# A change to a kernel

A Trainium2 kernel in raw Bass. Each change is traced through the code before it is run; then its result is given, and at the end why.

## The inputs

From the reference program:

~~~python
kernel_name = 'mk_gnn_preln_d1_gnn_r16_8da1f6'
~~~

The reference program's inputs, by name, type and shape:

~~~text
x: float32 [6250, 64]
src: int32 [206250]
dst: int32 [206250]
edge_attr_64: float32 [206250, 64]
L0_gnn_enc_node_w: float32 [64, 64]
L0_gnn_enc_node_b: float32 [64]
L0_gnn_enc_edge_w: float32 [64, 64]
L0_gnn_enc_edge_b: float32 [64]
L0_gnn_ln_g: float32 [4, 64]
L0_gnn_ln_b: float32 [4, 64]
L0_gnn_mlp1_w: float32 [4, 64, 128]
L0_gnn_mlp1_b: float32 [4, 128]
L0_gnn_mlp_ln_g: float32 [4, 128]
L0_gnn_mlp_ln_b: float32 [4, 128]
L0_gnn_mlp2_w: float32 [4, 128, 64]
L0_gnn_mlp2_b: float32 [4, 64]
L0_gnn_t: float32 [4]
~~~

## The kernel

This version passes the check below. Parts that the changes do not touch are left out, as marked.

~~~python
from contextlib import ExitStack
import numpy as np
import concourse.bass as bass
from concourse import mybir
from concourse.alu_op_type import AluOpType as ALU
FP32 = mybir.dt.float32
BF16 = mybir.dt.bfloat16
I32 = mybir.dt.int32
ACT = mybir.ActivationFunctionType
AX = mybir.AxisListType
EPS_MSG = 1e-07
LN_EPS = 1e-05
NEG = -3.0e38
RSQRT_SEED = 0x5F3759DF
OVER = (36, 21, 20, 19, 18, 18, 17, 17, 16, 16, 16, 15, 15, 15, 15, 14, 14, 14, 14, 13, 13, 13, 13,
        12, 12, 12, 12, 12, 11, 11, 11, 11, 11, 10, 10, 10, 10, 9, 9, 9, 9, 8, 8, 8, 7, 7, 6, 6, 5)
EDGES = (64,) + (54,) * 2 + (52,) * 2 + (50,) * 4 + (48,) * 8 + (46,) * 8 + (44,) * 10 + (42,) * 14
SCATTERED = 14
EP_SLICES, EP_SLOTS = 3, 24
RING, GB_BLOCKS = 60, 6
class Shapes:
    def __init__(self, nodes, edges, layers):
        self.N, self.E, self.L = nodes, edges, layers
        self.mid = edges // 2
        self.b_tile = (self.mid - 64) // 128
        self.tiles = (-(-self.mid // 128), -(-edges // 128) - self.b_tile)
        self.blocks = -(-(max(self.tiles) + 1) // 8) * 2
        self.NT = 4 * self.blocks
        self.pairs = -(-(nodes // 2 + 60) // 128)
        self.NP = 128 * self.pairs
        self.ns_hi = nodes // 2 + 40
        self.ns_lo = nodes - self.ns_hi
        self.front = self.NP - self.ns_lo
        assert self.ns_lo >= 128 * (self.pairs - 1) and self.ns_hi + self.NP < nodes + 128
        self.RP = 2 * self.NP + 128
        self.ND = -(-nodes // 128)
        self.NN = 128 * self.ND
        assert self.ND == len(OVER) == len(EDGES) == 2 * self.pairs - 1
        self.singles = 23
        self.groups = [(b, 1) for b in range(self.singles)]
        self.groups += [(b, 2) for b in range(self.singles, self.ND, 2)]
        self.G = len(self.groups)
        self.ones = [sum(n for _, n in self.groups[:s]) for s in range(self.G + 1)]
        assert self.ones[-1] == self.ND and self.G == 36
        self.turn = self.ND // 2
        ends = [d // 2 if d % 2 else self.ND - 1 - d // 2 for d in range(self.ND)]
        self.sorted = ends[self.turn:] + ends[:self.turn]
        self.place = [self.sorted.index(b) for b in range(self.ND)]
        self.V = [OVER[b] for b in self.sorted]
        self.K = [EDGES[b] for b in self.sorted]
        self.S = [self.G + v for v in self.V]
        self.SP = max(self.S)
        self.voff = [sum(self.V[:d]) for d in range(self.ND + 1)]
        self.units = [(0,)] + [(d, d + 1) for d in range(1, self.ND, 2)]
        self.where = {d: (u, i) for u, ds in enumerate(self.units) for i, d in enumerate(ds)}
        self.RT = self.NN + 1
        self.TC = -(--(-edges // 128) // 127)
        self.CH = 128 * self.TC
        self.NC = -(-edges // 512)
        self.SB = -(-(edges + 64) // 2048)
        self.ring = RING
        self.gb_at, self.gb_after, end = [], {}, 0
        for d, v in enumerate(self.V):
            at = end if end + v <= self.ring else 0
            end = at + v
            held = [e for e in range(d) if max(at, self.gb_at[e]) < min(end, self.gb_at[e] + self.V[e])]
            self.gb_at.append(at)
            self.gb_after[d] = max(held + [d - GB_BLOCKS, -1])
            if d:
                self.gb_after[d] = max(self.gb_after[d], self.gb_after[d - 1])
        edges_of = [self.groups[s][0] for s in range(0, self.G, 8)] + [self.ND]
        self.parts = list(zip(edges_of, edges_of[1:]))
        self.at = [128 * sum(self.S[:d]) for d in range(self.ND + 1)]
        self.put = self.place[-SCATTERED:]
        rest = self.place[:-SCATTERED]
        self.matched = [(rest[0],)] + list(zip(rest[1::2], rest[2::2]))
        assert SCATTERED % 2 == 0 and len({self.K[d] for d in self.put}) == 1
PACK = {}
# ... lines 79 to 83 left out
PACK_COLS = _at
CONST = {}
# ... lines 86 to 92 left out
CONST_COLS = _at
KEEP_COLS = CONST["wn"][0]
class Count:
    def __init__(self, sem):
        self.sem, self.n = sem, 0
    def __call__(self, ins, by=1):
        ins.then_inc(self.sem, by)
        self.n += by
        return self.n
class Landed:
    def __init__(self, sem):
        self.sem, self.n = sem, 0
    def __call__(self, ins):
        ins.then_inc(self.sem, 16)
        self.n += 16
        return self.sem, self.n
def scratch(nc, S, T):
    def dram(name, shape, dt=FP32):
        T[name] = nc.dram_tensor(name, shape, dt, kind="Internal").ap()
# ... lines 112 to 122 left out
def build(nc, S, T):
    PE, VE, AE, GP, SP = nc.tensor, nc.vector, nc.scalar, nc.gpsimd, nc.sync
    ND, G = S.ND, S.G
    top = ExitStack()
    def sb(name, shape, dt=FP32, ctx=None):
        return (ctx or top).enter_context(nc.sbuf_tensor(name, shape, dt))
    with top:
        sems = [top.enter_context(nc.semaphore(f"m{i}")) for i in range(56)]
        assert [s.num for s in sems] == list(range(sems[0].num, sems[0].num + len(sems)))
# ... lines 132 to 137 left out
        def fresh():
            return Count(pe_s), Count(ve_s), Count(ae_s)
        def clear_all():
            nc.all_engine_barrier()
            GP.dma_reset(range(gq_s[0].num, gq_s[-1].num + 1))
            GP.sem_clear(range(sems[0].num, sems[-1].num + 1))
            nc.all_engine_barrier()
        def vwait(value):
            VE.wait_ge(ve_s, value)
        def awaits(engine, *tokens):
            for token in tokens:
                engine.wait_ge(*token)
        bank = [top.enter_context(nc.psum_tensor(f"bank{i}", [128, 512], FP32)) for i in range(8)]
# ... lines 151 to 159 left out
        srt = sb("srt_t", [128, ND, 4])
# ... lines 161 to 193 left out
        def straight(steps):
            while True:
                try:
                    next(steps)
                except StopIteration as e:
                    return e.value
# ... lines 200 to 237 left out
            def load(b):
                if b >= 4:
                    SP.wait_ge(pe_s, k_enc[b - 4])
                ea_at[b] = ea_l[b % 4](SP.dma_start(
                    ea[:, b % 4, :], T["ea2"][:, 1024 * b:1024 * b + 1024]))
# ... lines 243 to 270 left out
        def prepare():
            P, V, A = fresh()
            W = S.CH + 128
            with ExitStack() as pc:
# ... lines 275 to 301 left out
                one = sb("one", [128, 128], FP32, pc)
# ... lines 303 to 307 left out
                ni = sb("ni", [128, 3, ND], I32, pc)
# ... lines 309 to 311 left out
                tmp = sb("tmp", [128, ND], FP32, pc)
# ... lines 313 to 337 left out
                def variances(i):
                    g, n = groups[i]
                    PE.wait_ge(ae_s, k_q[i])
                    for q in range(n):
                        j = g + q
                        k_v[i] = P(PE.matmul(bank[7][:, 2 * j:2 * j + 2],
                                             sq[:, i % 2, 128 * q:128 * q + 128], c["ms"],
                                             start=True, stop=True))
                def encode(i):
                    g, n = groups[i]
                    if i >= 2:
                        PE.wait_ge(ve_s, k_m[i - 2])
                    for j in range(g, g + n):
                        k_p[i] = P(PE.matmul(
                            bank[5 + i % 2][:, 128 * (j - g):128 * (j - g) + 128],
                            xr[:, 128 * j:128 * j + 128], c["wn"], start=True, stop=True))
# ... lines 354 to 368 left out
                begun = [0]
                def encode_to(step):
                    while begun[0] <= step:
                        next(encoding)
                        begun[0] += 1
# ... lines 374 to 391 left out
                def fetch_rows(d):
                    if d >= 4:
                        GP.wait_ge(ve_s, k_row[d - 4])
                    row_at[d] = rw_l[d % 4](GP.indirect_dma_start(
                        rw[:, d % 4, :], None, T["dch"],
                        bass.IndirectOffsetOnAxis(ap=ni[:, 0, d:d + 1], axis=0)))
# ... lines 398 to 429 left out
                N = S.CH + 64
                def as_far_back(r, to):
                    a = 64 - r if r % 2 == 0 else 63 - r
                    return V(VE.tensor_tensor(to, key[:, 0, 64:64 + N],
                                              key[:, r % 2, a:a + N], ALU.is_equal))
# ... lines 435 to 493 left out
                V(VE.tensor_tensor(nb[:, :], c["bn"], be, ALU.add))
                VE.wait_ge(pe_s, k_v[len(groups) - 1])
                k = V(VE.tensor_scalar(mu[:, 0, :], bank[7][:, 0:n2], LN_EPS, None, ALU.add))
                k = straight(rsqrt_steps(V, mu[:, 0, :], mu[:, 1, :], mu[:, 2, :], mu[:, 3, :],
                                         mui[:, :], k))
                vwait(k)
                for i, (g, n) in enumerate(groups):
# ... lines 501 to 503 left out
                    k_m[i] = V(VE.tensor_tensor(
# ... lines 505 to 507 left out
                        ALU.mult))
                vwait(k_m[len(groups) - 1])
                k_zo = V(VE.tensor_tensor(zo[:, :, :], zs[:, :, :], nb[:, None, :].broadcast_to(
                    [128, S.pairs, 128]), ALU.add))
# ... lines 512 to 529 left out
                NB = 64 * ND
# ... lines 531 to 588 left out
                vwait(k)
                VE.wait_ge(ae_s, k_b[len(k_b) - 1])
                k = V(VE.tensor_tensor(scan, scan, before, ALU.add))
                vwait(k)
                k = V(VE.tensor_tensor(scan, scan, flat, ALU.mult))
                vwait(k)
                k = V(VE.tensor_reduce(rank, scan.rearrange("p (b d) -> p d b", b=64),
                                       AX.X, ALU.add))
                vwait(k)
                q = V(VE.tensor_copy(ni[:, 0, :], rank))
                vwait(k)
                k_back = V(VE.tensor_scalar(rl, rank, 128.0 * (ND // 2) - 0.5, None, ALU.is_gt))
                vwait(q)
                k = V(VE.tensor_scalar(ni[:, 1, :], ni[:, 0, :], 7, None, ALU.logical_shift_right))
                vwait(k)
                k = V(VE.tensor_scalar(cf, ni[:, 1, :], -512.0, 128.0 * (2 * ND - 3), ALU.mult,
                                       ALU.add))
                q = V(VE.scalar_tensor_tensor(tmp[:, :], ni[:, 1, :], 128.0, rank, ALU.mult,
                                              ALU.add))
                vwait(max(k, k_back))
                k = V(VE.tensor_tensor(cf, cf, rl, ALU.mult))
                vwait(max(k, q))
                k = V(VE.scalar_tensor_tensor(tmp[:, :], tmp[:, :], 128.0, cf, ALU.add, ALU.add))
                vwait(k)
                k = V(VE.tensor_scalar(cf, tmp[:, :], 128.0 * S.turn - 0.5, -128.0 * ND,
                                       ALU.is_gt, ALU.mult))
                vwait(k)
                V(VE.scalar_tensor_tensor(ni[:, 2, :], tmp[:, :], 128.0 * (ND - S.turn), cf,
                                          ALU.add, ALU.add))
                for i, v in enumerate((rp, deg, nodes, ov)):
                    k = V(VE.tensor_copy(node4[:, :, i], v))
                GP.wait_ge(ve_s, k)
                for d in range(ND):
                    srt_at = srt_l(GP.indirect_dma_start(
                        T["srt"], bass.IndirectOffsetOnAxis(ap=ni[:, 2, d:d + 1], axis=0),
                        node4[:, d, :], None))
                awaits(AE, srt_at)
                got_r = r_l(AE.dma_start(srt[:, :, :], T["srt"].rearrange("(d p) c -> p d c",
                                                                          p=128)))
                awaits(VE, got_r, got_t)
                k = None
                for i, (a, b, op) in enumerate(((srt[:, :, 3], c["most_v"], ALU.is_gt),
                                                (srt[:, :, 1], c["most_k"], ALU.is_gt),
                                                (srt[:, :, 1], c["real"], ALU.is_lt))):
                    if k:
                        vwait(k)
                    k = V(VE.tensor_tensor(tmp[:, :], a, b, op))
                    vwait(k)
                    k = V(VE.tensor_reduce(bad[:, 1 + i:2 + i], tmp[:, :], AX.X, ALU.max))
                vwait(k)
                k = V(VE.tensor_scalar(tmp[:, 0:S.L], tin[:, :], 0.0, None, ALU.is_le))
                vwait(k)
                k = V(VE.tensor_reduce(bad[:, 4:5], tmp[:, 0:S.L], AX.X, ALU.max))
# ... lines 642 to 652 left out
        def sorted_path():
            with ExitStack() as fc:
                z = sb("z", [128, S.pairs, 128], FP32, fc)
                npd = sb("npd", [128, ND], FP32, fc)
                wri = sb("wri", [128, ND], I32, fc)
                dci = sb("dci", [128, ND], I32, fc)
                outi = sb("outi", [128, ND], I32, fc)
                ovi = sb("ovi", [128, S.voff[-1]], I32, fc)
                with ExitStack() as yc:
                    lay(z, npd, wri, dci, outi, ovi, yc)
                h = sb("h", [128, S.pairs, 128], FP32, fc)
                VE.memset(h[:, :, :], 0.0).then_inc(e_s, 1)
                VE.wait_ge(e_s, 1)
                VE.sem_clear(e_s)
                xb = [sb(f"xb{i}", [128, 64 * max(S.S[i::2])], FP32, fc) for i in (0, 1)]
                gb = sb("gb", [128, 64 * S.ring], FP32, fc)
                mx = sb("mx", [128, 64 * -(-S.SP // 2)], FP32, fc)
                cm = sb("cm", [128, 2, 2, 64], FP32, fc)
                ds = sb("ds", [128, 2, 2, 128], FP32, fc)
                nt = sb("nt", [128, 1], FP32, fc)
                zb = sb("zb", [128, 2, 2, 160], FP32, fc)
                zr = sb("zr", [128, 2, 2, 64], FP32, fc)
                oh2 = sb("oh_layers", [128, 2, 128 * S.ones[-1]], BF16, fc)
                layer_args = (oh2, z, h, npd, wri, dci, outi, ovi, xb, gb, mx, cm, ds, nt,
                              zb, zr)
                ep = sb("ep_layers", [128, EP_SLICES, EP_SLOTS, 128], FP32, fc)
                layer_args += (ep,)
                landed = {
                    "pack": Landed(pk_s), "oh": [Landed(s) for s in st_s[2:4]],
                    "zp": [Landed(s) for s in ld_s[0:len(S.parts)]],
                    "gb": [Landed(s) for s in (*gq_s[0:2], *gq_s[4:6], *gq_s[10:12])],
                    "rows": [Landed(s) for s in gq_s[2:4]], "xg": [Landed(s) for s in gq_s[6:8]],
                    "x": [Landed(s) for s in gq_s[8:10]]}
                link = {n: {} for n in ("x_free", "oh_free", "x", "oh", "rows")}
                counts = fresh()
                for number in range(S.L):
                    layer(number, layer_args, counts, landed, link)
        def lay(z, npd, wri, dci, outi, ovi, yc):
            P, V, A = fresh()
            units = S.matched
            last = len(units) - 1
            K = [S.K[ds[0]] for ds in units]
            M = [S.S[ds[0]] for ds in units]
            KP, MP = ([len(ds) * v[u] for u, ds in enumerate(units)] for v in (K, M))
# ... lines 697 to 704 left out
            WIDE = 102
# ... lines 706 to 772 left out
            def fill(work, to, *waits):
                m = n_fill[0]
                n_fill[0] += 1
                if m >= 4:
                    PE.wait_ge(ae_s, k["ev"][m - 4])
                q, src = work(bank[4 + m % 4])
                q = P(q)
                AE.wait_ge(pe_s, q)
                for w in waits:
                    AE.wait_ge(*w)
                k["ev"][m] = A(AE.copy(to, src(bank[4 + m % 4])))
                return q, k["ev"][m]
# ... lines 785 to 807 left out
                    def work(b):
                        return (PE.transpose(b[0:KP[u], 0:128], kc[:, c, 0:KP[u]], ident),
                                lambda b: b[0:KP[u], 0:128])
                    k["turned"], k["kct"][u] = fill(work, to, *last_use)
            def turn_edges(u):
                awaits(PE, at["edge"][u])
                rows = edge[:, u % 2, 0:64 * KP[u]].rearrange("p (k f) -> p k f", f=64)
                for f in range(0, 64, 4):
                    def work(b):
                        for j in range(4):
                            q = PE.transpose(b[0:KP[u], 128 * j:128 * j + 128],
                                             rows[:, :, f + j], ident)
                        return q, lambda b: b[0:KP[u], :].rearrange("p (f d) -> p f d", f=4)
                    w = [(pe_s, k["spread"][u - 1])] if u else []
                    _, k["byk"] = fill(work, byk3[0:KP[u], f:f + 4, :], *w)
                    yield
# ... lines 824 to 828 left out
                def slots(i):
                    a, g = starts[i], n_hot[0]
                    n = min(5, 128 - a)
                    n_hot[0] += 1
                    if g >= 3:
                        VE.wait_ge(pe_s, k["put"][g - 3])
                    k["hot"][g] = V(VE.tensor_tensor(
                        hot[0:kp, g % 3, 0:n, 0:mp],
                        iota1[0:kp, None, 0:mp].broadcast_to([kp, n, mp]),
                        kct[0:kp, a:a + n][:, :, None].broadcast_to([kp, n, mp]), ALU.is_equal))
# ... lines 839 to 848 left out
                    def work(b):
                        for j in range(n):
                            at_d = 65 * (a + j)
                            q = PE.matmul(b[0:mp, WIDE * j:WIDE * j + WIDE],
                                          hot[0:kp, g % 3, j, 0:mp],
                                          byk[0:kp, at_d:at_d + WIDE], start=True, stop=True)
                        return q, lambda b: b[0:mp, 0:WIDE * n].rearrange(
                            "p (d f) -> p d f", d=n)[:, :, 0:65]
# ... lines 857 to 872 left out
                    def work(b):
                        for j in range(m):
                            q = PE.transpose(b[:, mp * j:mp * j + mp], bys[0:mp, :, f + j],
                                             ident[0:mp, 0:mp])
                        return q, lambda b: b[:, 0:mp * m].rearrange("p (f s) -> p f s", f=m)
# ... lines 878 to 885 left out
            def rows(d, own):
# ... lines 887 to 889 left out
                if n >= 2:
                    VE.wait_ge(pe_s, k["turn"][n - 2])
                q = V(VE.tensor_tensor(lcf[:, r, :], own[:, 0:G], base, ALU.subtract))
                k["split", d] = V(VE.tensor_copy(ovi[:, S.voff[d]:S.voff[d + 1]],
                                                 own[:, G:S.S[d]]))
                PE.wait_ge(ve_s, q)
                if n >= 2:
                    PE.wait_ge(ae_s, k["row"][n - 2])
                k["turn"][n] = P(PE.transpose(bank[r][0:G, 0:128], lcf[:, r, :], ident))
                AE.wait_ge(pe_s, k["turn"][n])
                if n >= 2:
                    awaits(AE, at["row"][n - 2])
                k["row"][n] = A(AE.copy(rowt[0:G, r, :], bank[r][0:G, 0:128]))
                SP.wait_ge(ae_s, k["row"][n])
                if n >= 2:
                    awaits(SP, at["cb"][n - 2])
                    SP.wait_ge(ve_s, k["eq"][n - 2])
                at["row"][n] = row_l[r](SP.dma_start(T["rowc"][r], rowt[0:G, r, :]))
                awaits(SP, at["row"][n])
                at["cb"][n] = cb_l[r](SP.dma_start(cb[:, r, :], T["rowc"][r:r + 1].rearrange(
                    "o s i -> o (s i)").broadcast_to([128, 128 * G])))
# ... lines 911 to 949 left out
            def fetch_half(j, h):
                if j:
                    awaits(GP, at["sc"][j - 1, h])
                d, start = S.put[j], (rpi, rph)[h]
                at["prows"][j, h] = pe_l[h](GP.indirect_dma_start(
                    prows[:, h, :], None, T["enc"],
                    bass.IndirectOffsetOnAxis(ap=start[:, d:d + 1], axis=0)))
            def fetch_slots(j):
                d = S.put[j]
                u, i = S.where[d]
                if j >= 2:
                    GP.wait_ge(ve_s, k["ptg"][j - 2])
                at["pcm"][j] = pcm_l[j % 2](GP.indirect_dma_start(
                    pcm[:, j % 2, :], None, T["slotd"],
                    bass.IndirectOffsetOnAxis(ap=rpi[:, d:d + 1], axis=0)))
                at["z"] = zg_l(GP.indirect_dma_start(
                    z[:, u, 64 * i:64 * i + 64], None, T["zraw"],
                    bass.IndirectOffsetOnAxis(ap=dci[:, d:d + 1], axis=0)))
# ... lines 968 to 1015 left out
            def pick(j):
# ... lines 1017 to 1035 left out
                k["pick"][j] = q
            def two_to_one(many, few):
                done = object()
                while True:
                    left = [next(steps, done) for steps in (many, many, few)].count(done)
                    if left == 3:
                        return
                    for _ in range(3 - left):
                        yield
            scatters = scattering()
            each = -(-SCATTERED * KS // (2 * len(units)))
            def scatter(n):
                for _ in range(n):
                    next(scatters, None)
# ... lines 1050 to 1058 left out
            def make():
                owed[0] += share
                while owed[0] >= 1:
                    owed[0] -= 1
                    next(making, None)
            for u in range(len(units)):
# ... lines 1065 to 1080 left out
                n_put += put
                share = 1.1 * (len(eights) * (len(units[u]) + put) + 9 * put + 1) / steps
            for _ in making:
                pass
            for _ in scatters:
                pass
            assert n_put == SCATTERED
            awaits(SP, *(at["cell"][u] for u in (last - 1, last)), *at["oh"].values(), at["z"],
                   *(at["sc"][SCATTERED - 1, h] for h in (0, 1)))
            vwait(V.n)
            clear_all()
        def layer(number, args, counts, landed, link):
            (oh, z, h, npd, wri, dci, outi, ovi, xb, gb, mx, cm, ds, nt, zb, zr,
             ep) = args
            final = number == S.L - 1
            if number == 0:
                AE.preload_act_table_set("natural_log_exp_and_others")
            P, V, A = counts
            n_gp = 5
            xg = zr if final else None
            gps = bank[0:5]
            both, NA, NB = bank[5], bank[6][:, 0:256], bank[6][:, 256:512]
            top_x = bank[7][:, 0:128].rearrange("p (a f) -> p a f", a=2)
            pk_l, ohl_l, zp_l, ga_l, zs_l, xg_l, xl_l = (
                landed[n] for n in ("pack", "oh", "zp", "gb", "rows", "xg", "x"))
            from_rows, to_rows = T[f"ztab{number % 2}"], T[f"ztab{(number + 1) % 2}"]
            k = {n: {} for n in ("add", "pass", "over", "topx", "sub", "exp", "mul", "sums",
                                 "fold", "cm", "node")}
            at = {n: {} for n in ("x", "oh", "g", "xg")}
            def x_of(d, a, b):
                return xb[d % 2][:, 64 * a:64 * b]
            def slices(d):
                n = -(-S.S[d] // EP_SLOTS)
                w = 4 * -(-S.S[d] // (4 * n))
                return [(a, min(S.S[d], a + w)) for a in range(0, S.S[d], w)]
            ring_of, ring_user = {}, []
            def ring(d, i):
                if (d, i) not in ring_of:
                    ring_of[d, i] = len(ring_user)
                    ring_user.append((d, i))
                return ring_of[d, i] % EP_SLICES
            def load_x(d):
                if d % 2 in link["x_free"]:
                    SP.wait_ge(ve_s, link["x_free"][d % 2])
                return xl_l[d % 2](SP.dma_start(
                    x_of(d, 0, S.S[d]), T["ecell"][S.at[d]:S.at[d + 1], :].rearrange(
                        "(p s) f -> p (s f)", p=128)))
            def load_oh(d):
                if d % 2 in link["oh_free"]:
                    SP.wait_ge(pe_s, link["oh_free"][d % 2])
                return ohl_l[d % 2](SP.dma_start(oh[:, d % 2, :], T["ohd"][d]))
            def gathers(d):
                if S.gb_after[d] >= 0:
                    GP.wait_ge(ve_s, k["over"][S.gb_after[d]])
                for v in range(S.V[d]):
                    i, c = S.voff[d] + v, 64 * (S.gb_at[d] + v)
                    at["g"][d] = ga_l[d % GB_BLOCKS](GP.indirect_dma_start(
                        gb[:, c:c + 64], None, from_rows,
                        bass.IndirectOffsetOnAxis(ap=ovi[:, i:i + 1], axis=0)))
            def passes(d, j):
# ... lines 1141 to 1146 left out
                for s in range(8 * j, min(G, 8 * j + 8)):
                    b0, n = S.groups[s]
                    for b in range(b0, b0 + n):
                        at_oh = 128 * (S.ones[s] + b - b0)
                        for part in range(3):
                            q = PE.matmul(
                                gps[j % n_gp][:, 64 * (s % 8):64 * (s % 8) + 64],
                                oh[:, d % 2, at_oh:at_oh + 128],
                                zp[:, b, 64 * part:64 * part + 64],
                                start=(b == b0 and part == 0),
                                stop=(b == b0 + n - 1 and part == 2), skip_group_check=True)
                k["pass"][d, j] = link["oh_free"][d % 2] = P(q)
            before_pass = {}
            def add(d, j):
                if j == 0:
                    awaits(VE, at["x"][d])
                VE.wait_ge(pe_s, k["pass"][d, j])
                lo, hi = 8 * j, min(G, 8 * j + 8)
                x = x_of(d, lo, hi)
                k["add"][d] = V(VE.tensor_tensor(x, gps[j % n_gp][:, 0:64 * (hi - lo)], x,
                                                 ALU.add))
                nxt = (d, j + n_gp) if j + n_gp < JS else (d + 1, j % n_gp)
                before_pass[nxt] = k["add"][d]
            JS = -(-G // 8)
            def over(d):
                awaits(VE, at["g"][d])
                x = x_of(d, G, S.S[d])
                k["over"][d] = V(VE.tensor_tensor(x, gb[:, 64 * S.gb_at[d]:64 * (S.gb_at[d] + S.V[d])], x, ALU.add))
            def most(d):
                vwait(max(k["over"][d], k["add"][d]))
                top = mx[:, 64 * (d % 2):64 * (d % 2) + 64]
                if d >= 2:
                    VE.wait_ge(ae_s, k["cm"][d - 2])
                q = V(VE.tensor_reduce(top, x_of(d, 0, S.S[d]).rearrange(
                    "p (s f) -> p f s", f=64), AX.X, ALU.max))
                yield
                vwait(q)
                q = k["topx"][d] = V(VE.tensor_scalar(top_x[:, d % 2, :], top, 0.0,
                                                      None, ALU.max))
                u, i = S.where[d]
                AE.wait_ge(ve_s, q)
                if u >= 2:
                    AE.wait_ge(ve_s, k["node", "den"][u - 2])
                q = A(AE.activation(cm[:, u % 2, i, :], top, ACT.Relu))
                AE.wait_ge(ae_s, q)
                q = A(AE.activation(cm[:, u % 2, i, :], cm[:, u % 2, i, :], ACT.Exp,
                                    scale=nt[:, 0:1]))
                AE.wait_ge(ae_s, q)
                k["cm"][d] = A(AE.activation(cm[:, u % 2, i, :], cm[:, u % 2, i, :],
                                             ACT.Identity, scale=npd[:, d:d + 1]))
            def sub(d, i):
                a, b = slices(d)[i]
                r = ring(d, i)
                n = ring_of[d, i]
                if n >= EP_SLICES:
                    VE.wait_ge(pe_s, k["sums"][ring_user[n - EP_SLICES]])
                vwait(k["topx"][d])
                k["sub"][d, i] = V(VE.scalar_tensor_tensor(
                    ep[:, r, 0:b - a, 64:128],
                    x_of(d, a, b).rearrange("p (s f) -> p s f", f=64), 0.0,
                    top_x[:, d % 2, :][:, None, :].broadcast_to([128, b - a, 64]),
                    ALU.max, ALU.subtract))
                AE.wait_ge(ve_s, k["sub"][d, i])
                k["exp"][d, i] = A(AE.activation(ep[:, r, 0:b - a, 0:64],
                                                 ep[:, r, 0:b - a, 64:128], ACT.Exp,
                                                 scale=tcol))
            def mul(d, i):
                a, b = slices(d)[i]
                r = ring(d, i)
                VE.wait_ge(ae_s, k["exp"][d, i])
                k["mul"][d, i] = link["x_free"][d % 2] = V(VE.scalar_tensor_tensor(
                    ep[:, r, 0:b - a, 64:128],
                    x_of(d, a, b).rearrange("p (s f) -> p s f", f=64), 0.0,
                    ep[:, r, 0:b - a, 0:64], ALU.max, ALU.mult))
                PE.wait_ge(ve_s, k["mul"][d, i])
                if i == 0 and d:
                    PE.wait_ge(ve_s, k["fold"][d - 1])
                rows = ep[:, r, :, :].rearrange("p s f -> p (s f)")
                for c in range(a, b, 4):
                    w = 128 * min(4, b - c)
                    q = PE.matmul(both[:, 0:w], ident, rows[:, 128 * (c - a):128 * (c - a) + w],
                                  start=(c == 0), stop=(c + 4 >= S.S[d]),
                                  skip_group_check=True)
                k["sums"][d, i] = P(q)
            def fold(d):
                u, i = S.where[d]
                VE.wait_ge(pe_s, k["sums"][d, len(slices(d)) - 1])
                if u >= 2:
                    vwait(k["node", "den"][u - 2])
                k["fold"][d] = V(VE.tensor_reduce(
                    ds[:, u % 2, i, :], both[:, :].rearrange("p (g c) -> p c g", g=4),
                    AX.X, ALU.add))
            k["node", "den"], k["node", "z"], k["node", "out"] = {}, {}, {}
            k["node", "rows"] = {}
            zs_at = {}
            def node_unit(u):
                blocks = S.units[u]
                D, Q = ds[:, u % 2, :, 0:64], ds[:, u % 2, :, 64:128]
# ... lines 1245 to 1314 left out
                if u % 2 in link["rows"]:
                    awaits(VE, link["rows"][u % 2])
                vwait(q)
                to = zb[:, r, :, 0:64]
# ... lines 1319 to 1349 left out
            def store_rows(u):
                GP.wait_ge(ae_s, k["node", "rows"][u])
                for i, d in enumerate(S.units[u]):
                    zs_at[u] = link["rows"][u % 2] = zs_l[u % 2](GP.indirect_dma_start(
                        to_rows, bass.IndirectOffsetOnAxis(ap=wri[:, d:d + 1], axis=0),
                        zb[:, u % 2, i, :], None))
            now = {"unit": None, "part": None}
            def steps(n, last):
                for _ in range(n):
                    if now["unit"] and now["part"] != last:
                        part = next(now["unit"], "end")
                        if part == "gap":
                            if n < 99:
                                return
                            continue
                        now["part"] = part or now["part"]
                        if part == "end":
                            now["unit"] = None
            def load_pack():
                return pk_l(SP.dma_start(pack[:, :], T["pack"][number]))
            def first_of_pack():
                awaits(VE, got_p)
                k_nt = V(VE.tensor_scalar(nt[:, :], tcol, -1.0, None, ALU.mult))
                AE.wait_ge(ve_s, k_nt)
                awaits(AE, got_p)
                awaits(PE, got_p)
            def fetch_out(u):
                if u >= 2:
                    GP.wait_ge(ve_s, k["node", "out"][u - 2])
                for i, d in enumerate(S.units[u]):
                    at["xg"][d] = xg_l[u % 2](GP.indirect_dma_start(
                        xg[:, u % 2, i, :], None, T["x"],
                        bass.IndirectOffsetOnAxis(ap=outi[:, d:d + 1], axis=0)))
# ... lines 1383 to 1387 left out
            for e in (SP, GP):
                awaits(e, *link["rows"].values())
            got_z = [zp_l[i](SP.dma_start(
                zpw[:, a:b, :], from_rows[1 + 128 * a:1 + 128 * b, 64:160].rearrange(
                    "(b p) c -> p b c", p=128))) for i, (a, b) in enumerate(S.parts)]
            got_p = load_pack()
            if final:
                vwait(V.n)
                awaits(VE, *link["rows"].values())
                k_xg = V(VE.memset(xg[:, :, 1, :], 0.0))
                GP.wait_ge(ve_s, k_xg)
# ... lines 1399 to 1403 left out
            for d in range(ND):
# ... lines 1405 to 1425 left out
                for _ in most(d):
                    steps(1, "normed")
                ready = d and S.where[d - 1][0] != S.where[d][0]
                n = len(slices(d))
                if ready:
                    sub(d, 0)
                steps(99, "end" if ready else "turned")
                for i in range(1 if ready else 0, n):
                    sub(d, i)
                steps(99, "linear2")
                if d:
                    fold(d - 1)
                if ready:
                    now.update(unit=node_unit(S.where[d - 1][0]), part=None)
                    steps(99, "linear1")
                for i in range(n):
                    mul(d, i)
                    if i == n - 1:
                        steps(4, "normed")
            if not final:
                for p in (1, 0):
                    link["oh"][p], link["x"][p] = load_oh(p), load_x(p)
            fold(ND - 1)
            steps(99, "end")
            for u in k["node", "rows"]:
                if u not in zs_at:
                    store_rows(u)
            now.update(unit=node_unit(len(S.units) - 1), part=None)
            steps(99, "end")
            if not final:
                store_rows(len(S.units) - 1)
            if final:
                awaits(GP, *link["rows"].values())
        def general_path():
            with ExitStack() as gs:
                general_layers(gs)
        def general_layers(gs):
            NP, NT = S.NP, S.NT
# ... lines 1464 to 1471 left out
            xs = sb("xs", [128, S.pairs, 2, 64], FP32, gs)
# ... lines 1473 to 1484 left out
            P, V, A = fresh()
# ... lines 1486 to 1574 left out
            def rows_written(n_io):
                for a in (0, 1):
                    SP.wait_ge(tb_s[a], 32 * len(range(a, n_io[0], 2)))
            def node_pair(j, cnt, row0, n_io):
                P, V, A = cnt
# ... lines 1580 to 1587 left out
                D, Q = ds[:, :, 0:64], ds[:, :, 64:128]
# ... lines 1589 to 1658 left out
            def general():
                with ExitStack() as gc:
# ... lines 1661 to 1672 left out
                    def per_edge(body, chained):
                        with VE.Fori(0, 128) as e:
                            d = VE.value_load(dn[0:1, bass.ds(e, 1)], min_val=0, max_val=2 * NP)
                            body(d, e).then_inc(e_s, 1)
                            if chained:
                                VE.wait_ge(e_s, 1)
                                VE.sem_clear(e_s)
                    def one_tile(sweep, s, t):
                        P, V, A = fresh()
# ... lines 1682 to 1688 left out
                        GP.indirect_dma_start(ge[:, :], None, tbl, bass.IndirectOffsetOnAxis(
                            ap=ic[:, 0:1], axis=0)).then_inc(ga_s[0], 16)
                        VE.wait_ge(ld_s[1], 16)
                        k = V(VE.tensor_copy(df[:, 0, :], di[:, :]))
# ... lines 1693 to 1716 left out
                        def col(tile, i):
                            return tile[:, bass.ds(i, 1)]
# ... lines 1719 to 1745 left out
            def put_out(V, parts):
                vwait(V.n)
                for a, b in parts:
# ... lines 1749 to 1754 left out
                    SP.dma_start(rows_b.rearrange("(j p) f -> p j f", p=128), ov[:, a:b, 1, :]
                                 ).then_inc(o_s if a else x_s, 16)
                    SP.dma_start(T["out"][bass.ds(first_row + 128 * a, 128 * (b - a)), :]
                                 .rearrange("(j p) f -> p j f", p=128), ov[:, a:b, 0, :]
                                 ).then_inc(o_s, 16)
                    if a == last:
                        SP.wait_ge(o_s, 16 * (2 * len(out_parts) - 1))
            with nc.Fori(0, S.L) as number:
                SP.dma_start(pack[:, :], T["pack"][bass.ds(number, 1), :, :].rearrange(
# ... lines 1764 to 1766 left out
                P, V, A = fresh()
# ... lines 1768 to 1788 left out
def lay_out(S, a):
    N, E, NP, NT = S.N, S.E, S.NP, S.NT
# ... lines 1791 to 1793 left out
    ends = 128 * (S.b_tile + NT)
# ... lines 1795 to 1800 left out
    def tiles(v):
        two = np.stack([v[:128 * NT].reshape(NT, 128),
                        v[128 * S.b_tile:ends].reshape(NT, 128)], 1)
        return np.ascontiguousarray(two.transpose(2, 0, 1).reshape(128, 2 * NT))
# ... lines 1805 to 1821 left out
    def rows(v, times=1):
        v = np.asarray(v, f32)
        return np.broadcast_to(np.concatenate([v] * times), (128, times * v.size))
    def diagonal(w):
        n = w.shape[1]
        two = np.zeros((128, 2 * n), f32)
        two[:64, :n] = w
        two[64:, n:] = w
        return two
# ... lines 1831 to 1861 left out
def kernel(**inputs):
# ... lines 1863 to 1865 left out
    S = Shapes(a["x"].shape[0], a["src"].shape[0], a["L0_gnn_t"].shape[0])
    laid = lay_out(S, a)
    nc = bacc.Bacc("TRN2", target_bir_lowering=False, num_devices=1)
    T = {k: nc.dram_tensor("in_" + k, list(v.shape), mybir.dt.from_np(v.dtype),
                           kind="ExternalInput").ap() for k, v in laid.items()}
    T["out"] = nc.dram_tensor("out_0", [S.front + S.NN, 64], FP32, kind="ExternalOutput").ap()
# ... lines 1872 to 1876 left out
~~~

## The check

Each version is built for the chip and then run in the instruction-level simulator with its race detector on. The run must end, and the outputs must be finite and agree with the reference within bounds. A version can fail by a data race, a semaphore race, a deadlock, NaN or inf, wrong values, a read of memory that it has not written, or a refusal by the build. The simulator fills memory that was never written with NaN and refuses most reads of bytes that still belong to an earlier tile.

## Change 1, to the kernel above

~~~diff
--- before.py
+++ after.py
@@ -42,9 +42,12 @@
         self.G = len(self.groups)
         self.ones = [sum(n for _, n in self.groups[:s]) for s in range(self.G + 1)]
         assert self.ones[-1] == self.ND and self.G == 36
-        self.turn = self.ND // 2
-        ends = [d // 2 if d % 2 else self.ND - 1 - d // 2 for d in range(self.ND)]
-        self.sorted = ends[self.turn:] + ends[:self.turn]
+        few, half = self.ND - 8, (self.ND - 9) // 2
+        self.runs = [(0, 1, few + 4, 4), (4, 2, half, few - half), (5, 2, half // 2, half - half // 2),
+                     (5 + 2 * (half - half // 2), 2, 0, half // 2), (self.ND - 4, 1, few, 4)]
+        at = {p + step * i: b + i for p, step, b, n in self.runs for i in range(n)}
+        self.sorted = [at[d] for d in range(self.ND)]
+        assert sorted(self.sorted) == list(range(self.ND))
         self.place = [self.sorted.index(b) for b in range(self.ND)]
         self.V = [OVER[b] for b in self.sorted]
         self.K = [EDGES[b] for b in self.sorted]
@@ -597,34 +600,18 @@
                 vwait(k)
                 q = V(VE.tensor_copy(ni[:, 0, :], rank))
                 vwait(k)
-                k_back = V(VE.tensor_scalar(rl, rank, 128.0 * (ND // 2) - 0.5, None, ALU.is_gt))
-                vwait(q)
-                k = V(VE.tensor_scalar(ni[:, 1, :], ni[:, 0, :], 7, None, ALU.logical_shift_right))
-                vwait(k)
-                k = V(VE.tensor_scalar(cf, ni[:, 1, :], -512.0, 128.0 * (2 * ND - 3), ALU.mult,
-                                       ALU.add))
-                q = V(VE.scalar_tensor_tensor(tmp[:, :], ni[:, 1, :], 128.0, rank, ALU.mult,
-                                              ALU.add))
-                vwait(max(k, k_back))
-                k = V(VE.tensor_tensor(cf, cf, rl, ALU.mult))
-                vwait(max(k, q))
-                k = V(VE.scalar_tensor_tensor(tmp[:, :], tmp[:, :], 128.0, cf, ALU.add, ALU.add))
-                vwait(k)
-                k = V(VE.tensor_scalar(cf, tmp[:, :], 128.0 * S.turn - 0.5, -128.0 * ND,
-                                       ALU.is_gt, ALU.mult))
-                vwait(k)
-                V(VE.scalar_tensor_tensor(ni[:, 2, :], tmp[:, :], 128.0 * (ND - S.turn), cf,
-                                          ALU.add, ALU.add))
                 for i, v in enumerate((rp, deg, nodes, ov)):
                     k = V(VE.tensor_copy(node4[:, :, i], v))
                 GP.wait_ge(ve_s, k)
                 for d in range(ND):
                     srt_at = srt_l(GP.indirect_dma_start(
-                        T["srt"], bass.IndirectOffsetOnAxis(ap=ni[:, 2, d:d + 1], axis=0),
+                        T["srt"], bass.IndirectOffsetOnAxis(ap=ni[:, 0, d:d + 1], axis=0),
                         node4[:, d, :], None))
                 awaits(AE, srt_at)
-                got_r = r_l(AE.dma_start(srt[:, :, :], T["srt"].rearrange("(d p) c -> p d c",
-                                                                          p=128)))
+                for p, step, b, n in S.runs:
+                    got_r = r_l(AE.dma_start(
+                        srt[:, p:p + step * (n - 1) + 1:step, :],
+                        T["srt"][128 * b:128 * (b + n), :].rearrange("(d p) c -> p d c", p=128)))
                 awaits(VE, got_r, got_t)
                 k = None
                 for i, (a, b, op) in enumerate(((srt[:, :, 3], c["most_v"], ALU.is_gt),
@@ -667,6 +654,7 @@
                 xb = [sb(f"xb{i}", [128, 64 * max(S.S[i::2])], FP32, fc) for i in (0, 1)]
                 gb = sb("gb", [128, 64 * S.ring], FP32, fc)
                 mx = sb("mx", [128, 64 * -(-S.SP // 2)], FP32, fc)
+                xs = sb("xs", [128, 128 * -(-S.SP // 2)], FP32, fc)
                 cm = sb("cm", [128, 2, 2, 64], FP32, fc)
                 ds = sb("ds", [128, 2, 2, 128], FP32, fc)
                 nt = sb("nt", [128, 1], FP32, fc)
@@ -676,7 +664,7 @@
                 layer_args = (oh2, z, h, npd, wri, dci, outi, ovi, xb, gb, mx, cm, ds, nt,
                               zb, zr)
                 ep = sb("ep_layers", [128, EP_SLICES, EP_SLOTS, 128], FP32, fc)
-                layer_args += (ep,)
+                layer_args += (ep, xs)
                 landed = {
                     "pack": Landed(pk_s), "oh": [Landed(s) for s in st_s[2:4]],
                     "zp": [Landed(s) for s in ld_s[0:len(S.parts)]],
@@ -1091,7 +1079,7 @@
             clear_all()
         def layer(number, args, counts, landed, link):
             (oh, z, h, npd, wri, dci, outi, ovi, xb, gb, mx, cm, ds, nt, zb, zr,
-             ep) = args
+             ep, xs) = args
             final = number == S.L - 1
             if number == 0:
                 AE.preload_act_table_set("natural_log_exp_and_others")
@@ -1109,6 +1097,10 @@
             at = {n: {} for n in ("x", "oh", "g", "xg")}
             def x_of(d, a, b):
                 return xb[d % 2][:, 64 * a:64 * b]
+            def by_slot(t):
+                return t.rearrange("p (q t f) -> p q t f", t=2, f=64)
+            def woven(a, b):
+                return xs[:, 64 * a:64 * b].rearrange("p (q f t) -> p q t f", t=2, f=64)
             def slices(d):
                 n = -(-S.S[d] // EP_SLOTS)
                 w = 4 * -(-S.S[d] // (4 * n))
@@ -1162,23 +1154,33 @@
                     awaits(VE, at["x"][d])
                 VE.wait_ge(pe_s, k["pass"][d, j])
                 lo, hi = 8 * j, min(G, 8 * j + 8)
-                x = x_of(d, lo, hi)
-                k["add"][d] = V(VE.tensor_tensor(x, gps[j % n_gp][:, 0:64 * (hi - lo)], x,
-                                                 ALU.add))
+                if j == 0 and "read" in link:
+                    vwait(link["read"])
+                k["add"][d] = V(VE.tensor_tensor(
+                    woven(lo, hi), by_slot(gps[j % n_gp][:, 0:64 * (hi - lo)]),
+                    by_slot(x_of(d, lo, hi)), ALU.add))
                 nxt = (d, j + n_gp) if j + n_gp < JS else (d + 1, j % n_gp)
                 before_pass[nxt] = k["add"][d]
             JS = -(-G // 8)
             def over(d):
                 awaits(VE, at["g"][d])
-                x = x_of(d, G, S.S[d])
-                k["over"][d] = V(VE.tensor_tensor(x, gb[:, 64 * S.gb_at[d]:64 * (S.gb_at[d] + S.V[d])], x, ALU.add))
+                n = S.V[d] - S.V[d] % 2
+                row = gb[:, 64 * S.gb_at[d]:64 * (S.gb_at[d] + S.V[d])]
+                q = V(VE.tensor_tensor(woven(G, G + n), by_slot(row[:, 0:64 * n]),
+                                       by_slot(x_of(d, G, G + n)), ALU.add))
+                if S.V[d] % 2:
+                    end = woven(G + n, G + n + 2)
+                    V(VE.memset(end[:, 0, 1, :], 0.0))
+                    q = V(VE.tensor_tensor(end[:, 0, 0, :], row[:, 64 * n:64 * n + 64],
+                                           x_of(d, G + n, S.S[d]), ALU.add))
+                k["over"][d] = link["x_free"][d % 2] = q
             def most(d):
                 vwait(max(k["over"][d], k["add"][d]))
                 top = mx[:, 64 * (d % 2):64 * (d % 2) + 64]
                 if d >= 2:
                     VE.wait_ge(ae_s, k["cm"][d - 2])
-                q = V(VE.tensor_reduce(top, x_of(d, 0, S.S[d]).rearrange(
-                    "p (s f) -> p f s", f=64), AX.X, ALU.max))
+                q = V(VE.tensor_reduce(top, xs[:, 0:128 * -(-S.S[d] // 2)].rearrange(
+                    "p (q f t) -> p f q t", t=2, f=64), AX.XY, ALU.max))
                 yield
                 vwait(q)
                 q = k["topx"][d] = V(VE.tensor_scalar(top_x[:, d % 2, :], top, 0.0,
@@ -1201,23 +1203,25 @@
                 if n >= EP_SLICES:
                     VE.wait_ge(pe_s, k["sums"][ring_user[n - EP_SLICES]])
                 vwait(k["topx"][d])
+                n = b - a + (b - a) % 2
                 k["sub"][d, i] = V(VE.scalar_tensor_tensor(
-                    ep[:, r, 0:b - a, 64:128],
-                    x_of(d, a, b).rearrange("p (s f) -> p s f", f=64), 0.0,
-                    top_x[:, d % 2, :][:, None, :].broadcast_to([128, b - a, 64]),
+                    ep[:, r, 0:n, 64:128].rearrange("p (q t) f -> p q t f", t=2),
+                    woven(a, a + n), 0.0,
+                    top_x[:, d % 2, :][:, None, None, :].broadcast_to([128, n // 2, 2, 64]),
                     ALU.max, ALU.subtract))
                 AE.wait_ge(ve_s, k["sub"][d, i])
-                k["exp"][d, i] = A(AE.activation(ep[:, r, 0:b - a, 0:64],
-                                                 ep[:, r, 0:b - a, 64:128], ACT.Exp,
+                k["exp"][d, i] = A(AE.activation(ep[:, r, 0:n, 0:64],
+                                                 ep[:, r, 0:n, 64:128], ACT.Exp,
                                                  scale=tcol))
             def mul(d, i):
                 a, b = slices(d)[i]
                 r = ring(d, i)
                 VE.wait_ge(ae_s, k["exp"][d, i])
-                k["mul"][d, i] = link["x_free"][d % 2] = V(VE.scalar_tensor_tensor(
-                    ep[:, r, 0:b - a, 64:128],
-                    x_of(d, a, b).rearrange("p (s f) -> p s f", f=64), 0.0,
-                    ep[:, r, 0:b - a, 0:64], ALU.max, ALU.mult))
+                n = b - a + (b - a) % 2
+                rows = ep[:, r, 0:n, :].rearrange("p (q t) c -> p q t c", t=2)
+                k["mul"][d, i] = link["read"] = V(VE.scalar_tensor_tensor(
+                    rows[:, :, :, 64:128], woven(a, a + n), 0.0, rows[:, :, :, 0:64],
+                    ALU.max, ALU.mult))
                 PE.wait_ge(ve_s, k["mul"][d, i])
                 if i == 0 and d:
                     PE.wait_ge(ve_s, k["fold"][d - 1])
~~~

### Trace

1. The diff, in order.
 - `Shapes`: `turn` goes. `runs` now builds `sorted`, so `place`, `V`, `K`, `S`, `voff`, `gb_at`, `gb_after`, `at`, `put` and `matched` all move.
 - `prepare`: the block permutation arithmetic on `rl`, `cf`, `tmp`, `ni[:, 1]` and `ni[:, 2]` goes. The scatter uses `ni[:, 0]`, and five loads replace one on `r_l`.
 - `sorted_path`: new SBUF buffer `xs`, passed through `layer_args`.
 - `add` and `over`: outputs go to `woven` views of `xs`; a pad memset is added; `x_free` moves to `over`; `link["read"]` is new.
 - `most`: reduces `xs` over `AX.XY`.
 - `sub`, exp and `mul`: slot counts are rounded up to even, and `sub` and `mul` take an input from `woven`.

2. Is `runs` a permutation? `OVER` has 49 entries, so ND=49, few=41 and half=20.
 - Positions 0..3 hold blocks 45..48.
 - Positions 4,6,..,44 hold 20..40.
 - Positions 5,..,23 hold 10..19.
 - Positions 25,..,43 hold 0..9.
 - Positions 45..48 hold 41..44.
 The counts 4+21+10+10+4 give 49 with no overlap, and the assert agrees. `put` takes the places of blocks 35..48, which are exactly the fourteen entries of 42 in `EDGES`. The `len({...}) == 1` assert holds.

3. Does the load match the scatter? A node of rank r now lands in row r. Run `(4, 2, 20, 21)` reads rows 2560..5247 into `srt[:, 4:45:2, :]`, which is 21 blocks against 21. The single-step runs give slices 0:4 and 45:49. All 49 columns are written and the five destinations are disjoint. `got_r` is the running total after the fifth DMA. The Trainium skill (DMA: Bandwidth & Descriptors) warns that a partial count on a shared semaphore proves nothing. This wait asks for the total of everything issued on `r_l`, so it needs all five.

4. Which waits left with the removed block? `ni[:, 0, :]` is written by `q`, and GP waits for the later `k` of the last node4 copy on the same Vector counter, which covers it. The copies of `rp`, `deg`, `nodes` and `ov` follow `vwait(k)` of the rank reduction, itself later than the earlier Vector work. `tmp` is next written after `got_r`. What `lay_out` puts in `most_v`, `most_k` and `real` is left out.

5. Does the gather ring survive the new order? V by position starts 7,6,6,5,13,16,13,15.
 - Positions 0..5 occupy 0..53. Position 6 wraps to 0..13 and is held by 0 and 1. Position 7 takes 13..28 and is held by 2, 3 and 4.
 - In the middle, position 24 takes 24..35 and position 25 (V=36) wraps to 0..36. It overlaps 24, so `gb_after[25]` is 24.
 - The passing order had a closest distance of 2 (28 after 26); this one reaches 1.
 - `gathers(25)` needs `k["over"][24]` at build time. The call site is left out. A release at distance 1 is orderable, since `over(24)` precedes `over(25)`. A fixed lookahead of two would not be, but the forced monotone `gb_after` serves a loop that tests it.
 No fault is shown.

6. Space: the total cannot be formed because the pack and constant widths are left out. SP=72, so `xs` is 128*36*4 = 18432 B. `xb` goes from 18432+13056 to 12544+18432, saving 512 B. The printed layer buffers are roughly z and h 25600, small tables 3296, xb 30976, gb 15360, mx 9216, xs 18432, cm/ds/zb/zr 6656, oh2 25088 and ep 36864, about 171500 B. The usable size in the Trainium skill (SBUF) is about 208 KiB, or 212992 B. `xs` is allocated after `yc` closes, so the large `lay` scratch is not alive with it.

7. Bounds and parity of `woven`: `add` covers 0..8,..,32..36, all even. G=36, so S is odd exactly when V is odd. For V=21, n=20: the pairs fill 36..56, and `end` is 56..58. Slot 56 gets the last row and slot 57 gets 0.0. The highest column is slot 72 for V=36, equal to the `xs` width. Every slot read in `0:128 * -(-S//2)` is written.

8. Does the pad alter values? In the maximum it contributes 0. `top_x` then takes max with 0 and `cm` takes Relu, so nothing changes. In `mul` it gives max(0,0)*exp = 0. The sums use `128 * min(4, b - c)`, which stops at the real b and excludes the pad. Room in `ep`: S=49 gives w=20 and slices 20, 20, 9, the last becoming 10. An odd slice is below the multiple-of-four width, so rounding stays within 24 slots.

9. Do layouts agree? `(q f t) -> q t f` has steps 128,1,2, and `by_slot` has 128,64,1, so slot 2q+t, feature f matches on both sides. The reduce view `p f q t` leaves f and reduces q and t, giving [128,64]. `sub` writes `(q t) f` of `ep`, again slot 2q+t. The values agree.

10. Are the operands legal? The woven input needs three free dimensions, since t lies between q and f and cannot merge. For `tensor_tensor` the Trainium skill (DVE: scalar operands) names a layout of three 3-D patterns. That layout has no immediate, while `scalar_tensor_tensor` carries the immediate 0.0, so its layout is a different one and may hold fewer dimensions. The output merges to two; the woven one does not. The Trainium skill does not say what that instruction holds. This stays an open risk of refusal. `gps` is the only PSUM input of `add`, and `top_x` the only one of `sub`, within the one-PSUM-input rule.

11. Is `xs` protected between blocks? It is single-buffered. `mul(d-1, last)` sets `link["read"]` at the end of iteration d-1, and `add(d, 0)` does `vwait(link["read"])`. Later adds follow on the in-order Vector queue. `link` and `counts` persist over layers, so the first block of the next layer waits too. `over(d)` has no wait of its own and relies on being issued after `add(d, 0)`. Its call site is left out.

12. Is `xb` released too early? Its readers are now `add` and `over`. `load_x` waits for `over(d)`. If `over` is issued after the last add, the in-order Vector count covers all readers. If not, a load could overtake an add. The `max(over, add)` in `most` permits either, and the ordering lines are left out. `sub` and `mul` no longer touch `xb`, and no other printed reader remains.

13. Reads after writes: `most` waits for max(over, add), which covers the memset issued before the final `over` instruction. `sub` waits for `topx`, `mul` waits for the exp count, and ring reuse still waits for `sums`.

14. Weighing: arithmetic, coverage, padding and waits close. The risks still open are refusal of the three-dimensional woven operand in `scalar_tensor_tensor`, then the unseen order of `over` against `add`. The riskiest new access is `add(d, 0)` overwriting `xs`, and `if j == 0 and "read" in link: vwait(link["read"])` closes it. The forecast is a pass, with a sizeable doubt on the build.

Verdict before the run: it passes the check (chance of passing: 60 in 100).

### Result

The version was refused by the build.

~~~text
AssertionError: scalar_tensor_tensor: in0 lowers to [[4608, 128], [128, 12], [1, 2], [2, 64]], which has 3 free dimensions of more than one element; the compiler back end takes at most two besides the partition dimension (contiguous dimensions merge: slice or rearrange the operand so that they do, or issue one scalar_tensor_tensor per outer index) (the compiler back end: "ScalarTensorTensor instruction requires 2D or 3D inputs")
  line 1790, in build: sorted_path()
  line 677, in sorted_path: layer(number, layer_args, counts, landed, link)
  line 1438, in layer: sub(d, i)
  line 1207, in sub: k["sub"][d, i] = V(VE.scalar_tensor_tensor(
~~~

## Trying a fix

Step 10 left this open. In the message, in0 is `woven(a, a + n)` in `sub`: 12 slot pairs at step 128, 2 slots at step 1, 64 features at step 2, against two allowed. `mul` passes the same view. Fixing `t` per instruction leaves two free dimensions.

~~~diff
--- before.py
+++ after.py
@@ -1205,9 +1205,11 @@
                 vwait(k["topx"][d])
                 n = b - a + (b - a) % 2
-                k["sub"][d, i] = V(VE.scalar_tensor_tensor(
-                    ep[:, r, 0:n, 64:128].rearrange("p (q t) f -> p q t f", t=2),
-                    woven(a, a + n), 0.0,
-                    top_x[:, d % 2, :][:, None, None, :].broadcast_to([128, n // 2, 2, 64]),
-                    ALU.max, ALU.subtract))
+                for t in (0, 1):
+                    k["sub"][d, i] = V(VE.scalar_tensor_tensor(
+                        ep[:, r, 0:n, 64:128].rearrange(
+                            "p (q t) f -> p q t f", t=2)[:, :, t, :],
+                        woven(a, a + n)[:, :, t, :], 0.0,
+                        top_x[:, d % 2, :][:, None, :].broadcast_to([128, n // 2, 64]),
+                        ALU.max, ALU.subtract))
                 AE.wait_ge(ve_s, k["sub"][d, i])
                 k["exp"][d, i] = A(AE.activation(ep[:, r, 0:n, 0:64],
@@ -1220,7 +1222,8 @@
                 n = b - a + (b - a) % 2
                 rows = ep[:, r, 0:n, :].rearrange("p (q t) c -> p q t c", t=2)
-                k["mul"][d, i] = link["read"] = V(VE.scalar_tensor_tensor(
-                    rows[:, :, :, 64:128], woven(a, a + n), 0.0, rows[:, :, :, 0:64],
-                    ALU.max, ALU.mult))
+                for t in (0, 1):
+                    k["mul"][d, i] = link["read"] = V(VE.scalar_tensor_tensor(
+                        rows[:, :, t, 64:128], woven(a, a + n)[:, :, t, :], 0.0,
+                        rows[:, :, t, 0:64], ALU.max, ALU.mult))
                 PE.wait_ge(ve_s, k["mul"][d, i])
                 if i == 0 and d:
~~~

Each instruction now has at most two free dimensions in every operand, and the two parities together cover all `n` slots. The recorded counts belong to the second instruction, so the exp, the matmuls and the next `add` wait for both. The build stopped before the simulator ran, so a race could have been hidden: the left-out order of `over` against the last `add` decides whether `x_free` is early. That doubt is modest, and a pass is likelier. Chance of passing: 80 in 100.

The patched version was refused by the build.

~~~text
ValueError: Tensor name 'xs' already used (TensorDebugInfo(tensor_name='xs', format='NC', shape=VecI64([128, 4608])))
  line 1795, in build: general_path()
  line 1468, in general_path: general_layers(gs)
  line 1479, in general_layers: xs = sb("xs", [128, S.pairs, 2, 64], FP32, gs)
  line 131, in sb: return (ctx or top).enter_context(nc.sbuf_tensor(name, shape, dt))
~~~

### A second try, on top of the first

The first fault is gone: the build now finishes `sorted_path()` and stops later, in `general_path()`, at a second fault that the refusal had hidden. The change added `xs = sb("xs", [128, 128 * -(-S.SP // 2)], FP32, fc)`. With `SP` 72 that is the registered shape in the message, `[128, 4608]`. The unchanged `general_layers` then asks for `sb("xs", [128, S.pairs, 2, 64], FP32, gs)`. Both calls reach `nc.sbuf_tensor` on the same `nc`. Leaving `fc` ends the first allocation, but the message shows that its name stays taken. A repair has to give the new buffer a name of its own. The change's own line is the place, after the pattern of `oh_layers` and `ep_layers`; the Python variable can stay.

~~~diff
--- before.py
+++ after.py
@@ -655,5 +655,5 @@
                 gb = sb("gb", [128, 64 * S.ring], FP32, fc)
                 mx = sb("mx", [128, 64 * -(-S.SP // 2)], FP32, fc)
-                xs = sb("xs", [128, 128 * -(-S.SP // 2)], FP32, fc)
+                xs = sb("xs_layers", [128, 128 * -(-S.SP // 2)], FP32, fc)
                 cm = sb("cm", [128, 2, 2, 64], FP32, fc)
                 ds = sb("ds", [128, 2, 2, 128], FP32, fc)
~~~

The name `xs_layers` occurs nowhere in the printed code, and the change adds no other tensor name, so the clash closes without altering a shape, an address or a wait. The sorted path has already been allocated and built, so its space total holds. What remains is the simulator's first run of the change: the left-out order of `over` against the last `add`, and the split operands in `sub` and `mul`. A pass is likely. Chance of passing: 83 in 100.

The patched version passed the check.

Both refusals are gone, and the simulator ran to the end without a race or a wrong value; the patched version was not run on a chip. The patch cures the operand fault and the name clash. It keeps the `xs` layout and gives up the single instruction per slice: `sub` and `mul` each issue two, which together still cover the pad slot of an odd slice. The run does not disclose the left-out order of `over` against the last `add`.

## Why change 1 failed

By the first message, a `scalar_tensor_tensor` operand may keep at most two free dimensions of more than one element once contiguous ones merge. In `woven`, q would need step 2 to merge with t, and t would need step 128 to merge with f. Before the change, the `"p (s f) -> p s f"` view kept each slot's features contiguous.

By the second, a tensor name stays taken after its context closes. Until the change, only `general_layers` had asked for this one.

On a chip. The build refuses this version, so no program exists and nothing reaches a chip.

On a chip. The build refuses this version, so no program exists and nothing reaches a chip.

The trace in hindsight. Step 10 found the operand and then let it go: "may hold fewer dimensions", "This stays an open risk of refusal". Step 14 still forecast a pass.

Step 10 correctly saw that the three-pattern layout has no immediate, so it could not vouch for `scalar_tensor_tensor`. The printed code gave a hint: before the change, these calls in `sub` and `mul` used at most two free dimensions. The change was the first to give these two calls three that do not merge. That made the operand a reason to forecast a refusal.

No step asked about the tensor name. Step 6 counted the space of `xs` and when it is allocated, but did not look for `sb("xs", ...)` elsewhere, though that line of `general_layers` is printed. The first refusal hid this second fault, and the run after the first try showed it. The slot arithmetic of step 9 holds, and the patched version keeps that layout.

To carry over. When a change reinterleaves a buffer, write the lowered step and count of every operand that reads it and merge only contiguous pairs; a `scalar_tensor_tensor` input left with more than two free dimensions of more than one element is refused, even where `tensor_tensor` and `tensor_reduce` were built with such views. When it adds a buffer, search the whole build for the tensor name, closed contexts and other paths included.
